# A change to a kernel

A Trainium2 kernel in raw Bass. Each change is traced through the code before it is run; then its result is given, and at the end why.

## The inputs

The reference program's inputs, by name, type and shape:

~~~text
x: float32 [8192, 128]
adj: float32 [8192, 8192]
L0_gnn_gcn_w: float32 [128, 128]
L0_gnn_gcn_b: float32 [128]
L0_gnn_ln_g: float32 [128]
L0_gnn_ln_b: float32 [128]
L0_gnn_w_in: float32 [128, 512]
L0_gnn_conv_w: float32 [256, 4]
L0_gnn_conv_b: float32 [256]
L0_gnn_w_xp: float32 [256, 40]
L0_gnn_w_dt: float32 [8, 256]
L0_gnn_b_dt: float32 [256]
L0_gnn_A_log: float32 [256, 16]
L0_gnn_D_skip: float32 [256]
L0_gnn_w_out: float32 [256, 128]
L0_ffn_W_ih: float32 [512, 128]
L0_ffn_W_hh: float32 [512, 128]
L0_ffn_b_ih: float32 [512]
L0_ffn_b_hh: float32 [512]
L0_ffn_W_lin: float32 [2, 128]
L0_ffn_b_lin: float32 [2]
L0_ffn_fw_att: float32 [1, 128]
L0_ffn_bw_att: float32 [1, 128]
~~~

## The kernel

This version passes the check below. Parts that the changes do not touch are left out, as marked.

~~~python
from contextlib import ExitStack
import numpy as np
import concourse.bass as bass
from concourse import mybir
N = 8192
D = 128
P = 128
CH = 512
NC = N // CH
BLK = N // P
PB = 4
PIECES = BLK // PB
# ... lines 13 to 15 left out
DIRECT = NC - 3
DI = 256
HV = DI // P
DS = 16
TAPS = 4
HALO = TAPS - 1
# ... lines 22 to 24 left out
SEG = 32
WARM = 32
NSEG = N // SEG
SPC = CH // SEG
HS = NSEG // 2
BG = 2
# ... lines 31 to 40 left out
VSIZE = dict(gcn_b=1, ln_g=1, ln_b=1, conv_b=HV, conv_w=HV * TAPS, b_dt=HV, d_skip=HV, fw=1, bw=1,
             a_log=HV * DS, w_lin=2, b_lin=2)
VOFF, _o = {}, 0
for _n, _s in VSIZE.items():
    VOFF[_n] = _o
    _o += _s
VTOT = _o
# ... lines 48 to 53 stand in the diff
POST_STEPS = sum(s[2] == "post" for s in SHARED)
def shared_index(step, k, pre, post):
    if isinstance(k, int):
        before = PRE_STEPS * (min(k, NC + 1) - 1) + POST_STEPS * max(0, k - 3)
    else:
        before = (PRE_STEPS + POST_STEPS) * k - (PRE_STEPS + 3 * POST_STEPS)
    names = [s[0] for s in SHARED if (pre and s[2] == "pre") or (post and s[2] == "post")]
    return before + names.index(step)
# ... lines 62 to 70 left out
def wait(eng, sem, value):
    if not (isinstance(value, int) and value <= 0):
        eng.wait_ge(sem, value)
# ... lines 74 to 83 left out
def build(nc, adj_t, x_rows, x_t, weights, vectors, lstm_bias, out_t):
# ... lines 85 to 88 left out
    xl_dram = nc.dram_tensor("xl_scratch", (NC, P, CH), F32, kind="Internal").ap()
    ctx = ExitStack()
    with ctx:
        def sb(name, shape, dt=F32):
            return ctx.enter_context(nc.sbuf_tensor(name, shape, dt))
        def sem(name):
            return ctx.enter_context(nc.semaphore(name))
        xh = sb("xh", [P, (SEG + 1) * NSEG])
        xn = xh[:, 0:N].rearrange("p (b d) -> p b d", d=D)
        hs = xh[:, :].rearrange("p (t s) -> p t s", s=NSEG)
        ring = sb("ring", [P, RING * PB * CH])
        xls = ring[:, :].rearrange("p (c t) -> p c t", c=NC)
# ... lines 101 to 105 left out
        ones_w = sb("ones_w", [P, P])
# ... lines 107 to 112 left out
        c_two = sb("c_two", [P, CH])
# ... lines 114 to 116 left out
        flag = sb("flag", [1, 1], I32)
        WORK = 29 * 1024 + 128
        work = sb("work", [P, WORK])
        at = [0]
        def carve(n):
            a = at[0]
            at[0] += n
            assert at[0] <= WORK, at[0]
            return work[:, a:a + n]
        def halves(ap):
            return ap.rearrange("p (h t) -> p h t", h=HV)
        W2 = HV * CH
# ... lines 129 to 151 stand in the diff
            return ap.rearrange("p h (t s) -> p h s t", s=SPC)
        sq_rows = work[:, 0:GB * D].rearrange("p (b d) -> p b d", d=D)
        stat = work[:, 4096:4096 + 4 * BLK].rearrange("p (k b) -> p k b", k=4)
# ... lines 155 to 162 stand in the diff
        c_st = tg_c[:, NSEG:2 * NSEG]
# ... lines 164 to 170 stand in the diff
        passes = carve(1)
        wlin = carve(P)
        tie = carve(1)
# ... lines 174 to 184 stand in the diff
            o = WOFF[name]
            return w_sb[:, o + lo:o + (WSIZE[name] if hi is None else hi)]
        def V(name, i=0):
            return v_sb[:, VOFF[name] + i:VOFF[name] + i + 1]
        bank = [ctx.enter_context(nc.psum_tensor(f"bank{i}", [P, CH], F32)) for i in range(8)]
        mixed, shared = bank[0], bank[2]
        da = [bank[1][:, :], bank[7][:, :]]
        y_bank = [bank[0], bank[6]]
        ident = xh[:, CH:CH + P]
        c_sb = [xh[:, (2 + i) * CH:(3 + i) * CH] for i in range(2)]
        b_bank = [bank[3], bank[4]]
# ... lines 196 to 208 stand in the diff
        c_row_in = [sem(f"c_row_in{i}") for i in range(2)]
        c_stored = sem("c_stored")
        row_sum, row_mean, row_centred, row_sq = sems("row_sum row_mean row_centred row_sq")
        row_var, row_ln, row_rstd, xn_ready = sems("row_var row_ln row_rstd xn_ready")
        adj_used, mixed_copied = sems("adj_used mixed_copied")
        shared_written, shared_read = sems("shared_written shared_read")
        squared, ln_ready, rstd_ready, h_ready = sems("squared ln_ready rstd_ready h_ready")
        cen_ready, pool_hc_done = sems("cen_ready pool_hc_done")
        halo_ready, tap_ready, tap_done, u_ready, sz_ready = sems("halo_ready tap_ready tap_done u_ready sz_ready")
        high_ready, r1_ready, mid_rounded, mid_ready, low_ready = sems("high_ready r1_ready mid_rounded mid_ready low_ready")
        pos_dt, exp_dt, one_dt, log_dt = sems("pos_dt exp_dt one_dt log_dt")
        less_dt = sem("less_dt")
        rem_dt, sum_dt, dt_ready, dtu_ready = sems("rem_dt sum_dt dt_ready dtu_ready")
        b_ready, c_ready, da_ready, dbu_done = sems("b_ready c_ready da_ready dbu_done")
        scan_done, state_saved, hc_done, y_added = sems("scan_done state_saved hc_done y_added")
        c_copied, y_summed, ident_ready = sems("c_copied y_summed ident_ready")
        skip_ready, y_skip, y_ready = sems("skip_ready y_skip y_ready")
        y_half_sum, y_half, last_hc = sems("y_half_sum y_half last_hc")
        x1_stored, psq_ready, prstd_ready = sems("x1_stored psq_ready prstd_ready")
        xl_ready, xl_stored, xls_in = sems("xl_ready xl_stored xls_in")
        lstm_init, guess_ready, gates_ready = sems("lstm_init guess_ready gates_ready")
        out_gate_ready, sg_ready, ig_fc_ready = sems("out_gate_ready sg_ready ig_fc_ready")
        cell_ready, tc_ready, hid_ready = sems("cell_ready tc_ready hid_ready")
        agree_ready, agree_sum, flag_ready = sems("agree_ready agree_sum flag_ready")
        flag_seen, check_step = sems("flag_seen check_step")
        logit_ready, wsel_ready, cum_ready, h2_ready = sems("logit_ready wsel_ready cum_ready h2_ready")
        a_ready, e_ready, fin_ready, inc_ready = sems("a_ready e_ready fin_ready inc_ready")
        total_ready, k_ready, x1_in, out_ready, out_done = sems("total_ready k_ready x1_in out_ready out_done")
# ... lines 237 to 251 left out
        def make_xl(eng, ops, k):
            eng.wait_ge(prstd_ready, k - 2)
            if isinstance(k, int) and k - 3 >= DIRECT:
                dest = xls[:, k - 3, :]
                eng.wait_ge(adj_used, PIECES * NC)
            else:
                dest = xlc
                wait(eng, xl_stored, 16 * (k - 3))
            ops.tensor_tensor(out=dest, in0=xd, in1=prs, op=ALU.mult).then_inc(xl_ready, 1)
            if isinstance(k, int) and k - 3 >= DIRECT:
                eng.wait_ge(xl_ready, k - 2)
                ops.memset(xls[0:1, k - 3, :], 1.0).then_inc(xl_one, 1)
        @block.sync
        def _(sp):
            def load_x(g):
                cols = slice(g * GB * D, (g + 1) * GB * D)
# ... lines 268 to 285 stand in the diff
                        if isinstance(k, int) and k == 0:
                            if j + 1 < XG:
                                load_x(j + 1)
                            if j == PIECES - 1:
# ... lines 290 to 295 stand in the diff
            sp.wait_ge(x1_stored, 16 * NC)
            sp.wait_ge(xl_ready, NC)
            sp.dma_start(x1_all, x1_dram.rearrange("c p t -> p c t")).then_inc(x1_in, 16)
            for i in range(NC):
                sp.wait_ge(out_ready, i + 1)
                sp.dma_start(out_t[i], final[:, i, :]).then_inc(out_done, 16)
            sp.wait_ge(out_done, 16 * NC)
        @block.tensor
        def _(pe):
            def fold_bias():
                pe.wait_ge(fold_ready, 6)
                pe.wait_ge(bias_loaded, 16)
                nc.tensor.matmul(shared[:, :], less_first[:, :], W("w_ih"), start=True, stop=False)
                nc.tensor.matmul(shared[:, :], first_row[:, :], bias_rows, start=False, stop=True).then_inc(folded, 1)
                pe.wait_ge(w_ih_ready, 1)
            def step(k, par, adj, pre, scan, post):
                if isinstance(k, int) and k == 1:
                    pe.wait_ge(consts_in, 32)
                    pe.wait_ge(consts_ready, 1)
# ... lines 315 to 317 left out
                def shared_step(name, k=k, pre=pre, post=post):
                    i = shared_index(name, k, pre, post)
                    wait(pe, shared_read, i)
# ... lines 321 to 329 left out
                    elif name in ("xc0", "xc1", "z0", "z1"):
                        b = ("xc0", "xc1", "z0", "z1").index(name)
                        pe.wait_ge(h_ready, k)
                        ins = [(W("w_in", b * P, (b + 1) * P), ht)]
                    elif name == "dbc":
                        pe.wait_ge(u_ready, k)
                        out = shared[0:XPW, :]
                        ins = [(W("w_xp", h * XPW, (h + 1) * XPW), u[1 - par][:, h, :]) for h in range(HV)]
                    elif name in ("dt0", "dt1"):
                        h = int(name[2])
# ... lines 340 to 345 stand in the diff
                    elif name == "pcen":
                        ins = [(cen_w[:, :], x1c)]
                    else:
                        pe.wait_ge(psq_ready, k - 2)
                        ins = [(mean_w[:, :], psq)]
                    for n, (a, b) in enumerate(ins):
                        if name == "out" and k == NC + 2:
                            pe.wait_ge(y_half, n + 1)
                        last = nc.tensor.matmul(out, a, b, start=(n == 0), stop=(n == len(ins) - 1))
                    last.then_inc(shared_written, 1)
# ... lines 356 to 358 left out
                def spread_c(n):
# ... lines 360 to 366 left out
                    elif n >= 2:
                        wait(pe, hc_done, hc_count(cs, n - 2, False))
# ... lines 369 to 371 left out
                def spread_b(s):
                    if s < DS - 2 and scan:
                        wait(pe, dbu_done, DS * cs + (s + 1))
                        spread(b_bank, b_ready, s + 2, s)
                    if s >= DS - 2 and pre:
# ... lines 377 to 382 left out
                        wait(pe, dbu_done, DS * (k - 1) + (n - 1))
# ... lines 384 to 388 left out
                def state_sum(n, c):
# ... lines 390 to 395 left out
                    else:
                        wait_hc(pe, c, n)
                    for h in range(HV):
# ... lines 399 to 404 stand in the diff
                        if now is not None and slot == now + part and (pre if stage == "pre" else post):
                            if name != "pvar" or not pvar_late(k):
                                shared_step(name)
                if pvar_late(k - 1):
                    shared_step("pvar", k - 1, True, True)
                for s in range(16):
                    if scan and not drains(k) and s >= 1:
                        spread_c(s - 1)
                    if drains(k):
# ... lines 414 to 419 stand in the diff
                            wait(pe, mixed_copied, k)
                        r = s % RING
                        if not scan:
                            if isinstance(k, int) and k == 0 and s * PB % GB == 0:
                                pe.wait_ge(xn_ready, s * PB // GB + 1)
                        pe.wait_ge(adj_in[r], 16 * (PIECES // RING) * k + 16 * (s // RING + 1))
                        for b in range(PB):
                            if b == PB // 2:
                                mid_slot(s)
                            j = s * PB + b
                            a = ring[:, (r * PB + b) * CH:(r * PB + b + 1) * CH]
                            last = nc.tensor.matmul(mixed[:, :], xn[:, j, :], a, start=(j == 0), stop=(j == BLK - 1))
# ... lines 432 to 437 stand in the diff
                            state_sum(s - 2, cs)
                if scan and not drains(k):
                    spread_c(DS - 1)
            iterations(step)
# ... lines 442 to 448 stand in the diff
            pe.reg_mov(go_on, 1)
            def inputs(t, b):
                return xls[:, b * (NC // 2):(b + 1) * (NC // 2), bass.ds(t * SPC, SPC)]
            def input_part(t, tau_par, b, alone=False):
                for q in range(3):
                    last = nc.tensor.matmul(cell_gates[b][tau_par][:, q * HS:(q + 1) * HS], W("w_ih", q * D, (q + 1) * D),
# ... lines 455 to 474 stand in the diff
            def two_steps(t, done, first, last_pair, from_zero=False, earlier=None):
# ... lines 476 to 482 stand in the diff
                            input_part(t + e + 1, 1 - e, b)
            def run_steps(begin, done, from_zero=False, earlier=None):
                two_steps(begin, done, True, False, from_zero, earlier)
# ... lines 486 to 496 stand in the diff
            pe.wait_ge(guess_ready, 1)
            with pe.While(lambda: pe.snap(go_on)):
                pn = pe.snap(pass_no)
                run_steps(0, 2 * SEG * pn + 2 * WARM, earlier=SEG * pn)
# ... lines 501 to 507 stand in the diff
                pe.sem_inc(flag_seen, 1)
                pe.reg_load(go_on, flag[0:1, 0:1])
                pe.reg_add(pass_no, pass_no, 1)
        @block.scalar
        def _(act):
            act.dma_start(bias_rows, lstm_bias).then_inc(bias_loaded, 16)
            act.preload_act_table_set(LN_EXP)
            act.wait_ge(consts_ready, 1)
            for g in range(XG):
# ... lines 517 to 522 left out
                nc.scalar.activation(stat[:, 2, blk], stat[:, 1, blk], ACT.Ln,
                                     bias=eps[:, :], scale=1.0 / D).then_inc(row_ln, 1)
# ... lines 525 to 529 left out
            nc.scalar.activation(a_neg[:, :], v_sb[:, o:o + HV * DS], ACT.Exp).then_inc(init_done, 1)
            def step(k, par, adj, pre, scan, post):
                cs, q = k - 2, 1 - par
                def written(name):
                    act.wait_ge(shared_written, shared_index(name, k, pre, post) + 1)
                def pre_part(s):
                    if s == 0:
                        written("gcn")
                        nc.scalar.activation(ht, shared[:, :], ACT.Relu, bias=V("gcn_b")).then_inc(shared_read, 1)
                    if s == 1:
                        written("cen")
                        nc.scalar.activation(sq, shared[:, :], ACT.Square).then_inc(squared, 1)
                        nc.scalar.activation(ht, shared[:, :], ACT.Copy).then_inc(shared_read, 1)
                    if s == 2:
                        written("var")
                        wait(act, xl_ready, k - 3)
                        nc.scalar.activation(rs, shared[:, :], ACT.Ln, bias=eps[:, :]).then_inc(ln_ready, 1)
                        act.wait_ge(ln_ready, k)
                        nc.scalar.activation(shared[:, :], rs, ACT.Exp, scale=-0.5).then_inc(rstd_ready, 1)
                    if s == 3:
                        act.wait_ge(shared_read, shared_index("var", k, pre, post) + 1)
                        nc.scalar.activation(ht, ht, ACT.Identity, bias=V("ln_b"), scale=V("ln_g")).then_inc(h_ready, 1)
                    def tap(i, dest):
                        for h in range(HV):
                            if i == 0:
                                last = nc.scalar.activation(dest[:, h, :], xc[q][:, h, i:i + CH], ACT.Identity,
                                                            bias=V("conv_b", h), scale=V("conv_w", h * TAPS + i))
                            else:
                                last = nc.scalar.activation(dest[:, h, :], xc[q][:, h, i:i + CH], ACT.Copy,
# ... lines 559 to 592 left out
                    if s == 10:
                        for h in range(HV):
                            written(f"dt{h}")
                            nc.scalar.activation(wa[:, h, :], shared[:, :], ACT.Relu, bias=V("b_dt", h)).then_inc(pos_dt, 1)
                            nc.scalar.activation(wb[:, h, :], shared[:, :], ACT.Abs, bias=V("b_dt", h)).then_inc(shared_read, 1)
                    if s == 11:
                        act.wait_ge(shared_read, shared_index("dt1", k, pre, post) + 1)
# ... lines 600 to 606 left out
                    if s == 12:
                        act.wait_ge(r1_ready, k)
                        nc.scalar.activation(bc_mid[:, :], r1[0:PARTS * BC, :], ACT.Copy).then_inc(mid_rounded, 1)
                        act.wait_ge(mid_rounded, k)
                        nc.scalar.activation(bc_parts[q][BC:2 * BC, :], bc_mid[BC:2 * BC, :], ACT.Copy).then_inc(mid_ready, 1)
                def post_part(s):
                    if s == 0:
                        for h in range(HV):
                            last = nc.scalar.activation(yv[:, h, :], u[q][:, h, :], ACT.Copy, scale=V("d_skip", h))
                        last.then_inc(skip_ready, 1)
                    if s == 13:
                        act.wait_ge(shared_read, shared_index("out", k, pre, post) + 1)
                        act.dma_start(x1_dram[k - 3], x1c).then_inc(x1_stored, 16)
                        wait(act, xl_ready, k - 3)
                        written("pcen")
                        nc.scalar.activation(psq, shared[:, :], ACT.Square).then_inc(psq_ready, 1)
                        nc.scalar.activation(xd, shared[:, :], ACT.Copy).then_inc(shared_read, 1)
                    if s == 14 and not pvar_late(k):
                        post_deviation(k, pre, post)
                def post_deviation(k, pre, post, parts=(0, 1)):
                    i = shared_index("pvar", k, pre, post)
                    if 0 in parts:
                        act.wait_ge(shared_written, i + 1)
                        nc.scalar.activation(prs, shared[:, :], ACT.Ln, bias=eps[:, :]).then_inc(shared_read, 1)
                    if 1 in parts:
                        act.wait_ge(shared_read, i + 1)
                        nc.scalar.activation(prs, prs, ACT.Exp, scale=-0.5).then_inc(prstd_ready, 1)
                def copy_c(n):
                    act.wait_ge(c_ready, c_spreads(cs, n))
# ... lines 636 to 641 stand in the diff
                    act.wait_ge(c_stored, 16 * (cs + 1))
                    wait(act, pool_hc_done, hc_count(cs, n, True) - 2)
                    act.dma_start(c_rows[b], c_dram[cs, n:n + 1, :].broadcast_to([P, CH])).then_inc(c_row_in[b], 16)
                def save_state(c, n):
                    act.wait_ge(scan_done, HV * DS * c + HV * (n + 1))
                    nc.scalar.activation(hstate[:, HV * n:HV * n + HV], hb[n % 2][:, :, CH - 1],
                                         ACT.Copy).then_inc(state_saved, 1)
                for s in range(16):
                    if scan and s >= 1 and drains(k):
                        copy_c(s - 1)
                    if pre and s == 0:
                        act.wait_ge(adj_used, PIECES * k)
                        nc.scalar.activation(m1, mixed[:, :], ACT.Copy).then_inc(mixed_copied, 1)
                    if k == 1 and s == 0:
                        act.wait_ge(folded, 1)
                        nc.scalar.activation(W("w_ih"), shared[:, :], ACT.Copy).then_inc(w_ih_ready, 1)
                    if s == 0 and pvar_late(k - 1):
                        post_deviation(k - 1, True, True, (0,))
                    if scan:
                        if s == 0:
                            act.wait_ge(dt_ready, cs + 1)
                        for h in range(HV):
                            wait(act, scan_done, HV * DS * cs + (HV * (s - 1) + h + 1))
                            nc.scalar.activation(da[h], dt[par][:, h, :], ACT.Exp,
                                                 scale=a_neg[:, h * DS + s:h * DS + s + 1]).then_inc(da_ready, 1)
                        if s > 0:
# ... lines 668 to 673 stand in the diff
                        load_c(C_LOAD[s])
                    if pre:
# ... lines 676 to 681 stand in the diff
            act.preload_act_table_set("sigmoid_and_others")
            act.wait_ge(lstm_init, 2)
            pass_no = act.alloc_register("act_pass")
# ... lines 685 to 716 stand in the diff
                act.sem_inc(flag_seen, 1)
                act.reg_load(go_on, flag[0:1, 0:1])
                act.reg_add(pass_no, pass_no, 1)
        @block.gpsimd
        def _(pool):
            nc.gpsimd.memset(cen_w[:, :], -1.0 / D).then_inc(cen_ready, 1)
            pool.wait_ge(cen_ready, 1)
            nc.gpsimd.affine_select(out=cen_w[:, :], in_=cen_w[:, :], compare_op=ALU.not_equal, fill=1.0 - 1.0 / D, base=0,
# ... lines 725 to 743 left out
            def step(k, par, adj, pre, scan, post):
                cs, q = k - 2, 1 - par
                def add_tap(s):
                    i = s - 4
                    pool.wait_ge(tap_ready, TAPS * (k - 1) + (i + 1))
                    if i > 1:
                        pool.wait_ge(tap_done, HALO * (k - 1) + (i - 1))
# ... lines 751 to 776 left out
                def make_dtu():
                    pool.wait_ge(dt_ready, k)
                    nc.gpsimd.tensor_tensor(out=dtu[q], in0=dt[q], in1=u[q], op=ALU.mult).then_inc(dtu_ready, 1)
                def post_part(s):
                    if s == 0 and not drains(k):
                        pool.wait_ge(y_added, (DS - 1) * (k - 2))
                        pool.wait_ge(skip_ready, k - 2)
                        nc.gpsimd.tensor_tensor(out=yv, in0=yv, in1=acc, op=ALU.add).then_inc(y_skip, 1)
# ... lines 785 to 787 left out
                def gate_y():
                    pool.wait_ge(y_skip, k - 2)
                    pool.wait_ge(sz_ready, k - 2)
                    nc.gpsimd.tensor_tensor(out=by_step(yp), in0=by_token(yv), in1=by_token(sz[q]), op=ALU.mult).then_inc(y_ready, 1)
# ... lines 792 to 799 left out
                def make_hc(n):
# ... lines 801 to 803 left out
                    else:
# ... lines 805 to 807 left out
                        c = c_rows[b]
                    pool.wait_ge(scan_done, HV * DS * cs + HV * (n + 1))
                    if drains(k):
                        if n < 2:
                            pool.wait_ge(y_added, (DS - 1) * (NC - 2))
                        wait(pool, y_summed, DS * (cs - (NC - 2)) + (n - 1))
                    elif n >= 2:
                        pool.wait_ge(y_added, (DS - 1) * cs + max(n - 2, 1))
                    else:
# ... lines 817 to 825 stand in the diff
                    pool.wait_ge(ident_ready, 1)
                    nc.gpsimd.affine_select(out=ident, in_=ident, compare_op=ALU.not_equal, fill=1.0, base=0,
                                            pattern=[[-1, P]], channel_multiplier=1).then_inc(ident_ready, 1)
                if drains(k) and pvar_late(k - 1):
                    make_xl(pool, nc.gpsimd, k - 1)
                for s in range(16):
                    if post and s == 0:
# ... lines 833 to 839 left out
                    if post and drains(k) and k < NC + 2 and s == (2 if k == NC else 3):
                        gate_y()
                    if pre and drains(k) and planned(k, s, "pre") == 13:
# ... lines 843 to 848 left out
                    if pre and not drains(k) and s == 13:
# ... lines 850 to 854 left out
                if post and drains(k) and k < NC + 2:
# ... lines 856 to 863 left out
            with pool.While(lambda: pool.snap(go_on)):
                pn = pool.snap(pass_no)
# ... lines 866 to 876 left out
        def _(dve):
# ... lines 878 to 913 left out
            def step(k, par, adj, pre, scan, post):
# ... lines 915 to 930 left out
                def finish_y():
# ... lines 932 to 935 left out
                    else:
                        dve.wait_ge(y_summed, DS * (k - NC))
                        for h in range(HV):
                            last = nc.vector.tensor_tensor(out=yv[:, h, :], in0=yv[:, h, :], in1=y_bank[h][:, :], op=ALU.add)
# ... lines 940 to 987 left out
                for s in range(16):
# ... lines 989 to 998 left out
                    for h in range(HV):
                        dve.wait_ge(da_ready, HV * DS * cs + (HV * s + h + 1))
                        if h == 0:
                            dve.wait_ge(dbu_done, DS * cs + s + 1)
                            wait(dve, state_saved, DS * cs + (s - 1))
                            wait_hc(dve, cs, s - 2)
                        nc.vector.tensor_tensor_scan(hb[s % 2][:, h, :], da[h], dbu[s % 2][:, h, :],
                                                     hstate[:, HV * s + h:HV * s + h + 1],
                                                     ALU.mult, ALU.add).then_inc(scan_done, 1)
# ... lines 1008 to 1019 left out
            def cell_step(t, done, between=None):
                for b in range(2):
                    seg = slice(b * HS, (b + 1) * HS)
                    dve.wait_ge(sg_ready, done + b + 1)
                    nc.vector.tensor_tensor(out=ig_fc[b].rearrange("p (k s) -> p k s", k=2),
                                            in0=sg[b][:, 0:2 * HS].rearrange("p (k s) -> p k s", k=2),
                                            in1=tg_c_half[:, b], op=ALU.mult).then_inc(ig_fc_ready, 1)
                    dve.wait_ge(ig_fc_ready, done + b + 1)
                    nc.vector.tensor_tensor(out=c_st[:, seg], in0=ig_fc[b][:, 0:HS], in1=ig_fc[b][:, HS:2 * HS],
                                            op=ALU.add).then_inc(cell_ready, 1)
                    if between is not None:
                        between[2 * b]()
                    dve.wait_ge(tc_ready, done + b + 1)
                    nc.vector.tensor_tensor(out=hs[:, t + 1, seg], in0=sg[b][:, 2 * HS:3 * HS], in1=tc[b],
                                            op=ALU.mult).then_inc(hid_ready, 1)
                    if between is not None:
                        between[2 * b + 1]()
            with dve.Fori(SEG - WARM, SEG) as t:
                cell_step(t, 2 * t - 2 * (SEG - WARM))
            dve.wait_ge(hid_ready, 2 * WARM)
            nc.vector.tensor_copy(hs[:, 0, 1:NSEG], hs[:, SEG, 0:NSEG - 1])
# ... lines 1041 to 1046 stand in the diff
                pn = dve.snap(pass_no)
                hid_base = 2 * SEG * pn + 2 * WARM
                done = SEG * pn
                def select(u, q):
                    dve.wait_ge(logit_ready, done + u + 1)
                    nc.vector.scalar_tensor_tensor(out=wsel[q], in0=l_bank[q][:, 0:NSEG], scalar=tie, in1=hs[:, u + 1, :],
                                                   op0=ALU.is_gt, op1=ALU.mult).then_inc(wsel_ready, 1)
                def accumulate(u, q):
                    dve.wait_ge(wsel_ready, done + u + 3)
                    nc.vector.tensor_tensor(out=cum[q], in0=cum[1 - q], in1=wsel[q], op=ALU.add).then_inc(cum_ready, 1)
                def own_term(u, q):
                    cols = bass.ds(u * SPC, SPC)
                    dve.wait_ge(a_ready, done + u + 3)
                    nc.vector.scalar_tensor_tensor(out=final[:, :, cols], in0=by_chunk_seg(wsel[q]), scalar=negfw,
                                                   in1=final[:, :, cols], op0=ALU.mult, op1=ALU.add).then_inc(e_ready, 1)
                def sum_term(u, q):
                    cols = bass.ds(u * SPC, SPC)
                    dve.wait_ge(e_ready, done + u + 1)
                    dve.wait_ge(cum_ready, SEG * pn + pn + u + 2)
# ... lines 1066 to 1069 left out
                base = checks * pn + links_before
                k = [0]
                def then(ins):
                    k[0] += 1
                    ins.then_inc(check_step, 1)
                    dve.wait_ge(check_step, base + k[0])
                nc.vector.memset(cum[1], 0.0).then_inc(cum_ready, 1)
# ... lines 1077 to 1083 left out
                dve.wait_ge(hid_ready, hid_base + 2 * SEG)
                E = NSEG - 1
                nc.vector.tensor_tensor(out=diff[:, E:2 * E], in0=c_st[:, 0:E], in1=c_in[:, 1:NSEG], op=ALU.subtract)
                then(nc.vector.tensor_tensor(out=diff[:, 0:E], in0=hs[:, SEG, 0:E], in1=hs[:, 0, 1:NSEG], op=ALU.subtract))
                then(nc.vector.tensor_tensor(out=diff, in0=diff, in1=diff, op=ALU.mult))
                nc.vector.tensor_tensor(out=diff[:, E:2 * E], in0=diff[:, E:2 * E], in1=c_tol, op=ALU.is_le)
                then(nc.vector.tensor_scalar(diff[:, 0:E], diff[:, 0:E], TOL * TOL, None, ALU.is_le))
                nc.vector.reduce_sum(agree, diff, axis=AX.X).then_inc(agree_ready, 1)
                nc.vector.tensor_copy(hs[:, 0, 1:NSEG], hs[:, SEG, 0:E])
                then(nc.vector.tensor_scalar(passes, passes, 1.0, None, ALU.add))
                nc.vector.tensor_scalar(alive, passes, float(NSEG), None, ALU.is_lt)
# ... lines 1095 to 1101 stand in the diff
                        part()
                nc.vector.tensor_tensor_scan(inc[:, 1:1 + NSEG], cum[1], cum[1], inc[:, 0:1], ALU.add,
                                             ALU.bypass).then_inc(inc_ready, 1)
                dve.wait_ge(inc_ready, pn + 1)
                nc.vector.tensor_tensor(out=bw_total, in0=inc[:, NSEG:1 + NSEG], in1=V("bw"), op=ALU.mult).then_inc(total_ready, 1)
                dve.wait_ge(total_ready, pn + 1)
                nc.vector.tensor_scalar(k_seg, inc[:, 0:NSEG], fwbw, bw_total, ALU.mult, ALU.add).then_inc(k_ready, 1)
                dve.wait_ge(k_ready, pn + 1)
                dve.wait_ge(fin_ready, SEG * pn + SEG)
                dve.wait_ge(flag_ready, pn + 1)
# ... lines 1112 to 1156 left out
~~~

## The check

Each version is built for the chip and then run in the instruction-level simulator with its race detector on. The run must end, and the outputs must be finite and agree with the reference within bounds. A version can fail by a data race, a semaphore race, a deadlock, NaN or inf, wrong values, a read of memory that it has not written, or a refusal by the build. The simulator fills memory that was never written with NaN and refuses most reads of bytes that still belong to an earlier tile. The race detector takes semaphore waits and drains, with what follows from them, as order. Queue order serves between TensorE's matmuls and transposes, except in the row-tile case below; on another engine it does not order a compute instruction's write after an earlier compute instruction's read, whatever the distance. It also counts as data races, when nothing orders them, two engines on one PSUM bank and 32-partition quadrant, reads included; two matmuls from different row tiles of one tiling mode into one bank and quadrant; and two Pool instructions in which different Q7 cores both read or both write the same 16 partitions, the cores being counted from each operand's start partition. A wait on an engine's compute instruction covers its earlier compute instructions. Most reads of SBUF or PSUM bytes last written under another tensor's name are refused, padding included.

## Change 1, to the kernel above

~~~diff
--- before.py
+++ after.py
@@ -48,6 +48,7 @@
 SHARED = [("gcn", 0.5, "pre"), ("cen", 1, "pre"), ("var", 2, "pre"), ("xc0", 4, "pre"), ("xc1", 4.5, "pre"),
           ("z0", 5.5, "pre"), ("z1", 6.5, "pre"), ("dbc", 9, "pre"), ("dt0", 10, "pre"), ("dt1", 10.5, "pre"),
           ("out", 11.5, "post"), ("pcen", 12.5, "post"), ("pvar", 13.5, "post")]
+O_SHARED = 9
 POOL_HC = (1, 3, 8, 10)
 C_LOAD = {0: 1, 2: 3, 6: 8, 8: 10}
 PRE_STEPS = sum(s[2] == "pre" for s in SHARED)
@@ -129,23 +130,26 @@
         dbu = [halves(carve(W2)) for _ in range(2)]
         hb = [halves(carve(W2)) for _ in range(2)]
         hc = [halves(carve(W2)) for _ in range(2)]
-        xc = [halves(carve(HV * (HALO + CH + 1))) for _ in range(2)]
         u = [halves(carve(W2)) for _ in range(2)]
         sz = [halves(carve(W2)) for _ in range(2)]
-        dt = [halves(carve(W2)) for _ in range(2)]
-        dtu = [halves(carve(W2)) for _ in range(2)]
+        dt, dtu = [None, halves(carve(W2))], [None, halves(carve(W2))]
+        yv = halves(carve(W2))
+        yp = halves(carve(W2))
+        sq, rs = carve(CH), carve(CH)
+        xt = [carve(CH) for _ in range(2)]
+        late_only = at[0]
+        x1c, xd = carve(CH), carve(CH)
+        xlc = carve(CH)
+        c_rows = [carve(CH), c_two[:, :]]
+        scanned = at[0]
+        dt[0], dtu[0] = halves(carve(W2)), halves(carve(W2))
         acc = halves(carve(W2))
-        yv = halves(carve(W2))
         pre_only = at[0]
         wa, wb, wc, wd = (halves(carve(W2)) for _ in range(4))
-        m1, ht, sq, rs = (carve(CH) for _ in range(4))
+        m1, ht = (carve(CH) for _ in range(2))
         dbc, r1 = carve(CH), carve(CH)
-        xt = [carve(CH) for _ in range(2)]
-        x1c, xd = carve(CH), carve(CH)
+        xc = [halves(carve(HV * (HALO + CH + 1))) for _ in range(2)]
         psq, prs = sq, rs
-        yp = halves(carve(W2))
-        xlc = carve(CH)
-        c_rows = [carve(CH), c_two[:, :]]
         def by_token(ap):
             return ap.rearrange("p h (s t) -> p h s t", s=SPC)
         def by_step(ap):
@@ -155,8 +159,13 @@
         at[0] = 0
         x1_all = carve(N).rearrange("p (c t) -> p c t", c=NC)
         final = carve(N).rearrange("p (c t) -> p c t", c=NC)
-        assert at[0] <= pre_only
-        at[0] = pre_only
+        assert at[0] <= late_only
+        at[0] = late_only
+        wsel = [carve(NSEG) for _ in range(2)]
+        cum = [carve(NSEG) for _ in range(2)]
+        diff = carve(2 * NSEG)[:, 0:2 * (NSEG - 1)]
+        h2 = [carve(NSEG) for _ in range(2)]
+        assert at[0] == scanned
         c_in = carve(NSEG)
         tg_c = carve(2 * NSEG)
         tg_c_half = tg_c.rearrange("p (k b s) -> p b k s", k=2, b=2)
@@ -164,7 +173,6 @@
         sg = [carve(3 * HS) for _ in range(2)]
         ig_fc = [carve(2 * HS) for _ in range(2)]
         tc = [carve(HS) for _ in range(2)]
-        diff = carve(2 * (NSEG - 1))
         c_tol = carve(NSEG - 1)
         agree = carve(1)
         alive = carve(1)
@@ -174,11 +182,11 @@
         bw_total = carve(1)
         negfw = carve(1)
         fwbw = carve(1)
-        wsel = [carve(NSEG) for _ in range(2)]
-        cum = [carve(NSEG) for _ in range(2)]
-        h2 = [carve(NSEG) for _ in range(2)]
         inc = carve(1 + NSEG)
-        k_seg = carve(NSEG)
+        assert at[0] <= pre_only
+        k_seg = c_two[:, 0:NSEG]
+        at[0] = pre_only
+        o_in = [carve(N // BG).rearrange("p (c t) -> p c t", c=NC // BG) for _ in range(BG)]
         def by_chunk_seg(ap):
             return ap.rearrange("p (c s) -> p c s", s=SPC)
         def W(name, lo=0, hi=None):
@@ -196,13 +204,15 @@
         c_bank = [bank[5], bank[6]]
         cell_gates = [[bank[0], bank[1]], [bank[2], bank[3]]]
         out_gate = [bank[4], bank[5]]
-        count_ps = bank[4]
         l_bank = [bank[6], bank[7]]
+        count_ps = bank[6][:, NSEG:NSEG + 1]
+        o_bank = [bank[2]] * O_SHARED + [bank[i] for i in (7, 1, 3, 7, 6, 7, 6)]
         def sems(names):
             return [sem(n) for n in names.split()]
         consts_in, bias_loaded = sems("consts_in bias_loaded")
         consts_ready, sel_ready, init_done, fold_ready = sems("consts_ready sel_ready init_done fold_ready")
-        folded, w_ih_ready, xl_one = sems("folded w_ih_ready xl_one")
+        folded, w_ih_ready, xl_one, ones_stored = sems("folded w_ih_ready xl_one ones_stored")
+        o_made, o_saved, o_read, o_placed = sems("o_made o_saved o_read o_placed")
         x_in = [sem(f"x_in{i}") for i in range(XG)]
         adj_in = [sem(f"adj_in{i}") for i in range(RING)]
         xt_in = [sem(f"xt_in{i}") for i in range(2)]
@@ -268,18 +278,22 @@
                 sp.dma_start(xh[:, cols], x_rows[:, cols]).then_inc(x_in[g], 16)
             load_x(0)
             def step(k, par, adj, pre, scan, post):
+                if k == 2:
+                    sp.wait_ge(consts_ready, 1)
+                    sp.dma_start(xl_dram[0:DIRECT, 0, :].rearrange("c (r d) -> c r d", d=P),
+                                 ones_w[0:DIRECT, :].unsqueeze(1).broadcast_to([DIRECT, CH // P, P])).then_inc(ones_stored, 16)
                 if post:
                     wait(sp, x1_stored, 16 * (k - 4))
                     sp.dma_start(xt[1 - par], x_t[k - 3]).then_inc(xt_in[1 - par], 16)
                 if isinstance(k, int) and k == NC:
                     sp.wait_ge(xl_ready, k - 3)
-                    sp.dma_start(xl_dram[k - 4], xlc).then_inc(xl_stored, 16)
+                    sp.dma_start(xl_dram[k - 4, 1:P, :], xlc[1:P, :]).then_inc(xl_stored, 16)
                 if adj:
                     for j in range(PIECES):
                         r = j % RING
                         if j == 6 and not (isinstance(k, int) and k < 4):
                             sp.wait_ge(xl_ready, k - 3)
-                            sp.dma_start(xl_dram[k - 4], xlc).then_inc(xl_stored, 16)
+                            sp.dma_start(xl_dram[k - 4, 1:P, :], xlc[1:P, :]).then_inc(xl_stored, 16)
                         wait(sp, adj_used, PIECES * k + (j - RING + 1))
                         sp.dma_start(ring[:, r * PB * CH:(r + 1) * PB * CH],
                                      adj_t[k, :, j * PB * CH:(j + 1) * PB * CH]).then_inc(adj_in[r], 16)
@@ -290,6 +304,7 @@
                                 sp.dma_start(w_sb[:, :], weights).then_inc(consts_in, 16)
                                 sp.dma_start(v_sb[:, :], vectors).then_inc(consts_in, 16)
             iterations(step)
+            sp.wait_ge(ones_stored, 16)
             sp.wait_ge(adj_used, PIECES * NC)
             sp.wait_ge(xl_stored, 16 * DIRECT)
             sp.dma_start(xls[:, 0:DIRECT, :], xl_dram[0:DIRECT].rearrange("c p t -> p c t")).then_inc(xls_in, 16)
@@ -340,6 +355,8 @@
                         o = WOFF["w_dt"] + h * P
                         ins = [(w_sb[0:XPW, o:o + P], dbc[0:XPW, :])]
                     elif name == "out":
+                        if k == NC + 1:
+                            pe.wait_ge(o_saved, O_SHARED)
                         if k < NC + 2:
                             pe.wait_ge(y_ready, k - 2)
                         ins = [(W("w_out", h * D, (h + 1) * D), yp[:, h, :]) for h in range(HV)]
@@ -399,6 +416,19 @@
                         last = nc.tensor.matmul(y_bank[h][:, :], ident, hc[n % 2][:, h, :], start=(n == 0),
                                                 stop=(n == DS - 1))
                     last.then_inc(y_summed, 1)
+                def o_input(c):
+                    if c < O_SHARED:
+                        pe.wait_ge(xls_in, 16)
+                        pe.wait_ge(shared_read, shared_index("out", k, pre, post))
+                        wait(pe, o_saved, c)
+                    else:
+                        if c >= DIRECT:
+                            pe.wait_ge(xl_one, c - DIRECT + 1)
+                        if c < O_SHARED + 2:
+                            pe.wait_ge(scan_done, HV * DS * NC)
+                        if c >= O_SHARED + 3:
+                            pe.wait_ge(o_saved, c - 2)
+                    nc.tensor.matmul(o_bank[c][:, :], W("w_ih", 3 * D, 4 * D), xls[:, c, :], start=True, stop=True).then_inc(o_made, 1)
                 def shared_steps(s, part):
                     for name, slot, stage in SHARED:
                         now = planned(k, s, stage)
@@ -414,6 +444,15 @@
                         spread_b(s)
                         if scan:
                             spread_c(s)
+                    if k == NC + 2 and s == 0:
+                        o_input(O_SHARED)
+                    if k == NC + 2 and s == 2:
+                        o_input(O_SHARED + 1)
+                        o_input(O_SHARED + 2)
+                    if k == NC + 2 and s == 12:
+                        o_input(O_SHARED + 3)
+                    if k == NC + 2 and s == 14:
+                        o_input(O_SHARED + 4)
                     shared_steps(s, 0)
                     if adj:
                         if s == 0:
@@ -432,6 +471,8 @@
                         last.then_inc(adj_used, 1)
                     else:
                         mid_slot(s)
+                        if k == NC + 1 and 2 <= s < 2 + O_SHARED:
+                            o_input(s - 2)
                         if s < 2 and drains(k - 1):
                             state_sum(DS - 2 + s, cs - 1)
                         if scan and s >= 2:
@@ -442,7 +483,6 @@
             pe.wait_ge(lstm_init, 2)
             pe.wait_ge(w_ih_ready, 1)
             pe.wait_ge(xls_in, 16)
-            pe.wait_ge(xl_one, 1)
             pass_no = pe.alloc_register("pe_pass")
             go_on = pe.alloc_register("pe_go")
             pe.reg_mov(pass_no, 0)
@@ -455,20 +495,26 @@
                                             inputs(t, b), start=(q == 0), stop=alone and q == 2, skip_group_check=True)
                 if alone:
                     last.then_inc(gates_ready, 1)
-            def out_part(t, b, alone=False):
-                last = nc.tensor.matmul(out_gate[b][:, 0:HS], W("w_ih", 3 * D, 4 * D), inputs(t, b), start=True, stop=alone)
-                if not alone:
-                    last = nc.tensor.matmul(out_gate[b][:, 0:HS], W("w_hh", 3 * D, 4 * D), hs[:, t, b * HS:(b + 1) * HS],
-                                            start=False, stop=True)
-                last.then_inc(out_gate_ready, 1)
-            def hidden_part(t, tau_par, b, done):
-                wait(pe, hid_ready, done)
+            def o_alone(t, b):
+                nc.tensor.matmul(out_gate[b][:, 0:HS], W("w_ih", 3 * D, 4 * D), inputs(t, b), start=True,
+                                 stop=True).then_inc(out_gate_ready, 1)
+            def out_part(t, b, placed):
+                pe.wait_ge(o_placed, placed)
+                nc.tensor.matmul(out_gate[b][:, 0:HS], W("w_hh", 3 * D, 4 * D), hs[:, t, b * HS:(b + 1) * HS],
+                                 start=False, stop=True, skip_group_check=True).then_inc(out_gate_ready, 1)
+            def o_late(c):
+                pe.wait_ge(xl_one, c - DIRECT + 1)
+                pe.wait_ge(o_saved, c - 1)
+                nc.tensor.matmul(o_bank[c][:, :], W("w_ih", 3 * D, 4 * D), xls[:, c, :], start=True, stop=True).then_inc(o_made, 1)
+            def hidden_part(t, tau_par, b, done, first=False):
+                if not first:
+                    pe.wait_ge(hid_ready, done)
                 for q in range(3):
                     last = nc.tensor.matmul(cell_gates[b][tau_par][:, q * HS:(q + 1) * HS], W("w_hh", q * D, (q + 1) * D),
                                             hs[:, t, b * HS:(b + 1) * HS],
                                             start=False, stop=(q == 2), skip_group_check=True)
                 last.then_inc(gates_ready, 1)
-                out_part(t, b)
+                out_part(t, b, done)
             def logits(u, q, earlier):
                 pe.wait_ge(wsel_ready, earlier + u + 1)
                 nc.tensor.matmul(l_bank[q][:, 0:NSEG], wlin, hs[:, u + 1, :], start=True, stop=True).then_inc(logit_ready, 1)
@@ -476,7 +522,7 @@
                 for e in range(2):
                     for b in range(2):
                         if not (from_zero and e == 0):
-                            hidden_part(t + e, e, b, 0 if first and e == 0 else done + 2 * (t + e) + (b - 1))
+                            hidden_part(t + e, e, b, done + 2 * (t + e) + (b - 1), first and e == 0)
                         if earlier is not None and b == 1 and not (first and e == 0):
                             logits(t + (e - 1), 1 - e, earlier)
                         if not (last_pair and e == 1):
@@ -486,11 +532,17 @@
                 with pe.Fori(begin + 2, SEG - 3, 2) as t:
                     two_steps(t, done, False, False, False, earlier)
                 two_steps(SEG - 2, done, False, True, False, earlier)
+            pe.wait_ge(o_saved, O_SHARED + 3)
             for b in range(2):
-                if b == 1:
-                    pe.wait_ge(xl_one, 1 + NC - DIRECT)
-                input_part(SEG - WARM, 0, b, True)
-                out_part(SEG - WARM, b, True)
+                if b == 0:
+                    input_part(SEG - WARM, 0, b, True)
+                    o_alone(SEG - WARM, b)
+                    o_late(NC - 2)
+                else:
+                    pe.wait_ge(xl_one, NC - DIRECT)
+                    input_part(SEG - WARM, 0, b, True)
+                    o_alone(SEG - WARM, b)
+                    o_late(NC - 1)
             run_steps(SEG - WARM, -2 * (SEG - WARM), from_zero=True)
             for b in range(2):
                 input_part(0, 0, b)
@@ -501,7 +553,7 @@
                 pe.wait_ge(hid_ready, 2 * SEG * pn + 2 * (WARM + SEG))
                 logits(SEG - 1, 1, SEG * pn)
                 pe.wait_ge(agree_ready, pn + 1)
-                nc.tensor.matmul(count_ps[:, 0:1], ones_w[:, :], agree, start=True, stop=True).then_inc(agree_sum, 1)
+                nc.tensor.matmul(count_ps, ones_w[:, :], agree, start=True, stop=True).then_inc(agree_sum, 1)
                 for b in range(2):
                     input_part(0, 0, b)
                 pe.wait_ge(flag_ready, pn + 1)
@@ -636,6 +688,12 @@
                     act.wait_ge(adj_used, PIECES * NC)
                     wait_hc(act, cs, n - 2)
                     nc.scalar.activation(c_sb[n % 2], c_bank[0][:, :], ACT.Copy).then_inc(c_copied, 1)
+                def save_o(c):
+                    act.wait_ge(o_made, c + 1)
+                    if c == 0:
+                        act.wait_ge(dtu_ready, NC)
+                        act.wait_ge(c_stored, 16 * NC)
+                    nc.scalar.activation(o_in[c // (NC // BG)][:, c % (NC // BG), :], o_bank[c][:, :], ACT.Copy).then_inc(o_saved, 1)
                 def load_c(n):
                     i = POOL_HC.index(n)
                     b = (len(POOL_HC) * par + i) % 2
@@ -668,6 +726,8 @@
                             save_state(cs, s - 1)
                         elif not (isinstance(k, int) and k == 2):
                             save_state(cs - 1, DS - 1)
+                    if k == NC + 1 and 3 <= s < 3 + O_SHARED:
+                        save_o(s - 3)
                     if s == 0 and pvar_late(k - 1):
                         post_deviation(k - 1, True, True, (1,))
                     if scan and not drains(k) and s in C_LOAD:
@@ -676,6 +736,11 @@
                         pre_part(planned(k, s, "pre"))
                     if post:
                         post_part(planned(k, s, "post"))
+                    if k == NC + 2 and s == 1:
+                        for c in range(O_SHARED, O_SHARED + 3):
+                            save_o(c)
+                    if k == NC + 2 and s in (14, 15):
+                        save_o(O_SHARED + 3 + s - 14)
                 if scan and k == NC:
                     copy_c(DS - 1)
             iterations(step)
@@ -685,32 +750,53 @@
             go_on = act.alloc_register("act_go")
             act.reg_mov(pass_no, 0)
             act.reg_mov(go_on, 1)
-            def cell_step(t, e, done):
+            def save_o_late(c):
+                act.wait_ge(o_made, c + 1)
+                nc.scalar.activation(o_in[1][:, c - NC // BG, :], o_bank[c][:, :], ACT.Copy).then_inc(o_saved, 1)
+            def place_o(t, b):
+                nc.scalar.activation(out_gate[b][:, 0:HS], o_in[b][:, :, bass.ds(t * SPC, SPC)], ACT.Copy).then_inc(o_placed, 1)
+            def cell_step(t, e, done, following, opening=False):
                 for b in range(2):
                     act.wait_ge(gates_ready, done + b + 1)
                     g = cell_gates[b][e]
                     nc.scalar.activation(tg_c_half[:, b, 0, :], g[:, 2 * HS:3 * HS], ACT.Tanh)
                     nc.scalar.activation(sg[b][:, 0:2 * HS], g[:, 0:2 * HS], ACT.Sigmoid).then_inc(sg_ready, 1)
                     act.wait_ge(out_gate_ready, done + b + 1)
-                    nc.scalar.activation(sg[b][:, 2 * HS:3 * HS], out_gate[b][:, 0:HS], ACT.Sigmoid)
+                    nc.scalar.activation(sg[b][:, 2 * HS:3 * HS], out_gate[b][:, 0:HS], ACT.Sigmoid).then_inc(o_read, 1)
+                    if opening:
+                        if b == 1:
+                            save_o_late(NC - 2)
+                            save_o_late(NC - 1)
+                        act.wait_ge(o_saved, NC // BG if b == 0 else NC)
+                    act.wait_ge(o_read, done + b + 1)
+                    place_o(following, b)
                     act.wait_ge(cell_ready, done + b + 1)
                     nc.scalar.activation(tc[b], c_st[:, b * HS:(b + 1) * HS], ACT.Tanh).then_inc(tc_ready, 1)
             def double(u, q, earlier):
                 act.wait_ge(a_ready, earlier + u + 1)
                 nc.scalar.activation(h2[q], hs[:, u + 1, :], ACT.Copy, scale=2.0).then_inc(h2_ready, 1)
-            with act.Fori(SEG - WARM, SEG - 1, 2) as t:
+            assert WARM == SEG
+            cell_step(0, 0, 0, 1, True)
+            cell_step(1, 1, 2, 2)
+            with act.Fori(2, SEG - 3, 2) as t:
                 for e in range(2):
-                    cell_step(t + e, e, 2 * (t + e) - 2 * (SEG - WARM))
+                    cell_step(t + e, e, 2 * (t + e), t + (e + 1))
+            cell_step(SEG - 2, 0, 2 * (SEG - 2), SEG - 1)
+            cell_step(SEG - 1, 1, 2 * (SEG - 1), 0)
             with act.While(lambda: act.snap(go_on)):
                 pn = act.snap(pass_no)
                 base = 2 * SEG * pn + 2 * WARM
-                cell_step(0, 0, base)
-                cell_step(1, 1, base + 2)
+                cell_step(0, 0, base, 1)
+                cell_step(1, 1, base + 2, 2)
                 double(0, 0, SEG * pn)
-                with act.Fori(2, SEG - 1, 2) as t:
+                with act.Fori(2, SEG - 3, 2) as t:
                     for e in range(2):
-                        cell_step(t + e, e, base + 2 * (t + e))
+                        cell_step(t + e, e, base + 2 * (t + e), t + (e + 1))
                         double(t + (e - 1), 1 - e, SEG * pn)
+                for e in range(2):
+                    t = SEG - 2 + e
+                    cell_step(t, e, base + 2 * t, (t + 1) % SEG)
+                    double(t - 1, 1 - e, SEG * pn)
                 act.wait_ge(hid_ready, base + 2 * SEG)
                 double(SEG - 1, 1, SEG * pn)
                 act.wait_ge(flag_ready, pn + 1)
@@ -817,9 +903,6 @@
                         wait(pool, y_added, (DS - 1) * cs + (n - 1))
                     nc.gpsimd.tensor_tensor(out=hc[n % 2], in0=hb[n % 2], in1=c.unsqueeze(1).broadcast_to([P, HV, CH]),
                                             op=ALU.mult).then_inc(pool_hc_done, 1)
-                if isinstance(k, int) and k == NC + 1:
-                    pool.wait_ge(xls_in, 16)
-                    nc.gpsimd.memset(xls[0:1, 0:DIRECT, :], 1.0).then_inc(xl_one, 1)
                 if drains(k) and k == NC:
                     pool.wait_ge(adj_used, PIECES * NC)
                     nc.gpsimd.memset(ident, 0.0).then_inc(ident_ready, 1)
@@ -1041,6 +1124,7 @@
             link(nc.vector.tensor_copy(c_in[:, 1:NSEG], c_st[:, 0:NSEG - 1]))
             nc.vector.tensor_copy(c_st, c_in).then_inc(guess_ready, 1)
             dve.sem_inc(wsel_ready, 2)
+            dve.wait_ge(x1_stored, 16 * NC)
             dve.wait_ge(guess_ready, 1)
             links_before = n[0]
             with dve.While(lambda: dve.snap(go_on)):
@@ -1095,7 +1179,7 @@
                 then(nc.vector.tensor_copy(c_in[:, 1:NSEG], c_st[:, 0:E]))
                 nc.vector.tensor_copy(c_st, c_in)
                 dve.wait_ge(agree_sum, pn + 1)
-                nc.vector.scalar_tensor_tensor(out=flag[:, :], in0=count_ps[0:1, 0:1], scalar=float(2 * E * P),
+                nc.vector.scalar_tensor_tensor(out=flag[:, :], in0=count_ps[0:1, :], scalar=float(2 * E * P),
                                                in1=alive[0:1, :], op0=ALU.is_lt, op1=ALU.mult).then_inc(flag_ready, 1)
                 for last in (SEG - 2, SEG - 1):
                     for part in side(last, last % 2):
~~~

### Trace

1. Diff, in order.
   - `O_SHARED = 9`.
   - `work` is re-carved: `dt[0]`, `dtu[0]`, `acc` move above `scanned`; `xc` moves to the end.
   - `x1_all`/`final` lie under `late_only`; `wsel`, `cum`, `diff`, `h2` lie over x1c..c_rows[0]; `k_seg` goes into `c_two`; `o_in` is new.
   - `count_ps` moves to bank 6 column 256; `o_bank` and five semaphores are new.
   - SP writes ones into row 0 of `xl_dram` and stores only rows 1:P of `xlc`.
   - PE gets `o_input`, `o_late`, `o_alone` and a new `out_part`; the gate waits change.
   - ACT gets `save_o`, `save_o_late`, `place_o`, and its loop is peeled.
   - Pool loses the ones memset; DVE gains an `x1_stored` wait.

2. Space, in fp32 columns.
   - dbu, hb, hc end at 6144; u 8192; sz 10240; dt[1] and dtu[1] 12288; yv 13312; yp 14336; sq and rs 15360; xt 16384 = `late_only`.
   - x1c, xd, xlc, c_rows[0] reach 18432 = `scanned`. dt[0], dtu[0], acc reach 21504 = `pre_only`.
   - wa..wd reach 25600, m1 and ht 26624, dbc and r1 27648. xc adds 2·1032 to give 29712, against WORK = 29824.
   - `x1_all` + `final` = 16384, equal to `late_only`. The four late groups add 2048, meeting `== scanned`.
   - c_in to inc is about 2960 of 3072. `o_in` ends at 29696. All asserts hold on the printed carves.

3. Overlays. Does x1c still have a reader when `wsel` is written? The x1 store reads it; `dve.wait_ge(x1_stored, 16 * NC)` closes that.
   - `cum` over xd: `make_xl` reads xd. PE waits `xl_one` 3 before its b=1 inputs, and DVE reaches the passes through `guess_ready`, after those steps.
   - `diff` over xlc: the last store is covered by `xl_stored` 208, then `xls_in`, then PE.
   - `final` over rs and xt: the `x1_in` load waits `xl_ready` 16; the first write of `final` is left out.
   - The init writes over dt[0] and acc are left out too. If `par` is the parity of k, dt[0] is last scanned at k=16, before the LSTM.

4. `o_in` over wa..wd, m1, ht, dbc, r1, xc. `save_o(0)` runs at k=17, s=3 after `dtu_ready` 16 and `c_stored` 256. Pool's `make_dtu` at k=16 waits `dt_ready`, which follows the dt matmuls and arithmetic. A wait on an engine's compute instruction covers its earlier compute instructions, so taps and roundings are included. The C path ends in `c_stored`. No printed post step uses these buffers.

5. Ones row. SP at k=2 waits `consts_ready`, then writes 13 rows of 4×128 ones from `ones_w`. The memset of `ones_w` is left out. Rows 1:P come from 13 stores (k=4..16). The load of `xls` waits `ones_stored` 16, `adj_used` and `xl_stored` 208, so every byte is written first. `xl_one` now counts only chunks 13, 14, 15 as 1, 2, 3, matching `c - DIRECT + 1`.

6. k=17 shared bank. `shared_index("out",17)` = 10·16 + 3·14 = 202. Index `pvar` at 16 is 189 + 12 = 201, so `shared_read` ≥ 202 means every k=16 use of bank 2 was read. Then c waits `o_saved` c, so one output at a time sits in bank 2.
   - Does "out" waiting `o_saved` 9 deadlock? At slot 11.5 PE has already issued c=8 at s=10. ACT's `save_o(8)` at s=11 first needs scan 10, which needs hc 8, which needs sums through state 6 or so; PE issued sums through 8 at s=10. B and C spreads for s=11 precede the middle slot. It proceeds, unless `planned`, which is left out, moves "out" earlier.
   - `xls_in` needs SP past k=18, whose wait is `x1_stored` 16·14, chunk 13, stored at k=16. No cycle.

7. k=18 banks. c=9 (bank 7) and c=10 (bank 1) wait `scan_done` 512, after which `da` has no reader. c=11 (bank 3) follows on PE: each scan waited `dbu_done`, so bank 3 is free too.
   - c=12 reuses bank 7 after `o_saved` 10, which is c=9.
   - c=13 uses bank 6, which is `y_bank[1]`. PE took `y_half` 1 and 2 before both matmuls of "out", and "out" must precede the s=14 slot since ACT's later post parts lie in 0..15.
   - ACT at s=1 blocks for c=9..11; PE gives them by s=2 and needs only Pool, DVE and ACT's s=0 work.

8. LSTM entry. `o_saved` 12 frees banks 1, 2, 3 of o outputs; bank 2's last `pvar` is covered for b=1 by `xl_one` 3.
   - `o_late(14)` waits `o_saved` 13 (bank 7, c=12) and `o_late(15)` waits 14 (bank 6, c=13). ACT saves those at k=18 s=14 and 15, then both late ones at opening b=1, before waiting for 16. PE has issued `o_late(14)` after `o_alone(0)` and `o_late(15)` after `o_alone(1)`. No cycle.

9. Accumulation onto ACT data. The Trainium skill's PSUM page says ScalarE writes leave `has_written` alone and a matmul without `first_mm` adds where the bit is set. `o_alone` sets columns 0:128 of banks 4 and 5. Does a later start clear them? `count_ps` was in bank 4 and is now in bank 6; the cell gates start only in banks 0..3. The bits stay set, so W_hh·h is added to the placed value.

10. Counts. Warm-up: t=0 places 1 and 2 for step 1; PE at t=1 waits 2·1+(b−1) = 1, 2. Middle, t=16: 31, 32, the values placed by step 15. Step 31 places 63, 64 for step 0; pass 0 at t=0 waits 64−1 = 63 and 64. Pass end uses `(t + 1) % SEG` = 0, giving 127, 128; pass 1 waits those. `o_read` is done+b+1 alike. The peeled loops cover 0,1; 2..29; 30,31. PE does not touch banks 4 and 5 between a read and its place, since `out_part` waits the place.

11. `count_ps` against logits in bank 6. Could DVE read `l_bank[0]` during the count matmul? The count waits `agree_ready`, and the two last `side` calls come after DVE waited `agree_sum`. Earlier selects precede agree on DVE. The start clears bits, not the logits' data. The next logits into bank 6 follow PE's `flag_ready` wait.

12. `place_o` has a [P,128] output and a [P,8,16] input of equal count, in order (c, s), the same order in which `inputs` feeds the matmul. Whether the builder wants equal ranks for an activation is not stated. Operands are legal: ScalarE writes fp32 to PSUM.

13. Weighing: no printed line yields a fault. The riskiest new access is the W_hh matmul onto ACT-written out-gate data. It is closed by `pe.wait_ge(o_placed, placed)` and the bits set by `o_alone`. Residual doubt lies in the omitted init writes, `planned`, and `place_o`'s shapes. The forecast is that it passes.

Verdict before the run: it passes the check (chance of passing: 71 in 100).

### Result

The version failed with a semaphore race.

~~~text
SemaphoreRace: DVE (I-12842) increments semaphore 108:xl_one from 2 to 3 and is not ordered after PE (I-3690)'s wait for it >= 2, which can be met by Pool (I-9235) (incremented it to 2) and also by this update: on hardware the wait may pass after either.
~~~

## Trying a fix

The message says PE's wait for `xl_one` >= 2 can be met by Pool's increment to 2, while DVE's increment from 2 to 3 is ordered after neither. With Pool's ones memset removed, only `make_xl` increments `xl_one`, for chunks 13, 14 and 15. The wait is the new one in `o_late(NC - 2)`: 14 - 13 + 1 = 2. Pool makes chunk 14 in `make_xl(pool, nc.gpsimd, k - 1)` at k=18; DVE makes chunk 15. DVE's `xl_ready` wait for 16 covers Pool's product, but not the memset that follows it. DVE's memset could therefore increment first and stand in for row 0 of chunk 14. A repair must order each `xl_one` increment after those before it. Waiting in `make_xl` does so for all partial counts, including `o_input(13)`'s wait for 1.

~~~diff
--- before.py
+++ after.py
@@ -271,4 +271,5 @@
             if isinstance(k, int) and k - 3 >= DIRECT:
                 eng.wait_ge(xl_ready, k - 2)
+                wait(eng, xl_one, k - 3 - DIRECT)
                 ops.memset(xls[0:1, k - 3, :], 1.0).then_inc(xl_one, 1)
         @block.sync
~~~

The waits are for 0, 1 and 2, the first being skipped. DVE's third increment now follows Pool's second, which in turn follows the first, so no later chunk can meet a partial count. The added wait stands after the `xl_ready` wait, which already needs the earlier chunk's product; its memset needs nothing from the waiting engine, so no cycle is added. Space and totals stay the same. The main risk is another fault of the large change that this message hid. Chance of passing: 80 in 100.

The patched version passed the check.

The run confirms that ordering the `xl_one` increments among themselves removes the race, and it shows no second fault; the patched version was not run on a chip. The patch cures the fault. It gives up only the freedom of a later memset to run before an earlier one. The increments need not be ordered among themselves, as the try said they must: PE could instead wait for the total, 3, before `o_late(NC - 2)`, which would answer the wait that the message names. That Pool makes chunk 14 and DVE chunk 15 fits the message's counts, but the calls are left out. The try was wrong to place chunk 14 in the printed `make_xl(pool, nc.gpsimd, k - 1)` at k=18. That needs `pvar_late(17)`, and then `shared_step("pvar", k - 1, True, True)` would wait for `shared_read` 202 + 12 = 214, while there are only 10·16 + 3·16 = 208 shared steps. Pool's call for chunk 14 must be among the left-out lines.

## Why change 1 failed

The deciding rule is the race message's: an increment that a wait did not count, but that can meet it too, must be ordered after the wait, or else after the increments that it counted. A count below the total needs one of these orders for each increment that can meet it too.

Before the change PE waited for 1 and for 4. Four was the total, so no increment was left over. The 1 was Pool's memset for chunk 13, which likely lay before an `xl_ready` increment that the later chunks needed.

On a chip PE could read a wrong bias row, but DVE's path through ACT and PE is long; harm was not run and is unclear.

The trace in hindsight. Step 5 failed: "`xl_one` now counts only chunks 13, 14, 15 as 1, 2, 3, matching `c - DIRECT + 1`." It took a count for a chunk's identity, assuming that the increments come in chunk order, an order that the patched version has to add. Step 8 then gave `o_late(14)` only its `o_saved` 13 wait and never mentioned `xl_one` 2. Step 13's "no printed line yields a fault" was false in consequence: the new wait is printed, and the doubt was placed elsewhere.

The printed code showed the gap. `make_xl` takes `eng` and `ops`, so different engines can run it, and a Pool call, `make_xl(pool, nc.gpsimd, k - 1)`, is printed. The DVE call is not, but the shared helper was reason enough to ask whether every increment and wait on `xl_one` was ordered. Step 3's wait for 3, the total, was sound.

To carry over. When a change adds a wait for less than a semaphore's final count, list who makes each increment. If two engines do, check that every increment the wait does not count is ordered after the wait, or after the increments that it counts, since the count alone does not name the producer.
